# Filler transposes on the TensorEngine that bridge the wait for the weight gather, paced by the gather's semaphore

A Trainium2 kernel in raw Bass, reviewed for correctness before it was run.

## The reference

~~~python
import numpy as np
import jax
import jax.numpy as jnp
def _softmax(x, axis=-1):
    return jax.nn.softmax(x, axis=axis)
def _gelu(x):
    return jax.nn.gelu(x, approximate=True)
def _silu(x):
    return jax.nn.silu(x)
def _sigmoid(x):
    return jax.nn.sigmoid(x)
def _layernorm(x, axis=-1, eps=1e-05):
    m = jnp.mean(x, axis=axis, keepdims=True)
    v = jnp.var(x, axis=axis, keepdims=True)
    return (x - m) / jnp.sqrt(v + eps)
def _scatter_add(tgt, idx, src, axis=0):
    return tgt.at[idx].add(src)
def _segment_sum(src, seg, n):
    return jax.ops.segment_sum(src, seg, n)
kernel_name = 'mk_cond_resid_d2_seqx_r4_4a8c89'
def setup_inputs(seed: int=0):
    np.random.seed(seed)
    _w = jnp.asarray
    def _rec_inputs():
        import jax
        import jax.numpy as jnp
        _rk = jax.random.key(seed)
        x = -7.109e-05 + 0.9999 * jax.random.normal(jax.random.fold_in(_rk, 1), (128, 64, 512), jnp.float32)
        _lenS = 64 - jax.random.randint(jax.random.fold_in(_rk, 7), (128,), 0, max(1, 64 // 4) + 1, jnp.int32)
        _lenS2 = 64 - jax.random.randint(jax.random.fold_in(_rk, 8), (128,), 0, max(1, 64 // 4) + 1, jnp.int32)
        itok_B_0_7 = jax.random.randint(jax.random.fold_in(_rk, 11), (128,), 0, 8, jnp.int32)
        itok_B_1_198 = jax.random.randint(jax.random.fold_in(_rk, 12), (128,), 1, 199, jnp.int32)
        return (x, itok_B_0_7, itok_B_1_198)
    x, itok_B_0_7, itok_B_1_198 = _rec_inputs()
    def _L0_cond_setup():
        import jax, jax.numpy as jnp
        import numpy as np
        B, C, D, T, N_SUBJECTS = (128, 64, 64, 512, 8)
        key = jax.random.key(seed)
        kx, ks, kw = jax.random.split(key, 3)
        x = jax.random.normal(kx, (B, C, T), dtype=jnp.float32)
        subjects = jax.random.randint(ks, (B,), 0, N_SUBJECTS, dtype=jnp.int64)
        weights = jax.random.normal(kw, (N_SUBJECTS, C, D), dtype=jnp.float32) * (1.0 / C ** 0.5)
        return {'x': x, 'subjects': subjects, 'weights': weights}
    _L0_cond_all = _L0_cond_setup()
    _L0_cond_in = {k: v for k, v in _L0_cond_all.items() if k in ('weights',)}
    del _L0_cond_all
    def _L1_cond_setup():
        import jax, jax.numpy as jnp
        import numpy as np
        B, C, T = (128, 64, 512)
        S, D = (200, 64)
        key = jax.random.key(seed)
        k1, k2, k3 = jax.random.split(key, 3)
        x = jax.random.normal(k1, (B, C, T), dtype=jnp.float32)
        conditions = jax.random.randint(k2, (B,), 0, S, dtype=jnp.int64)
        weights = jax.random.normal(k3, (S, C, D), dtype=jnp.float32) / jnp.sqrt(jnp.float32(C))
        return {'x': x, 'conditions': conditions, 'weights': weights}
    _L1_cond_all = _L1_cond_setup()
    _L1_cond_in = {k: v for k, v in _L1_cond_all.items() if k in ('weights',)}
    del _L1_cond_all
    return {'x': x, 'itok_B_0_7': itok_B_0_7, 'itok_B_1_198': itok_B_1_198, 'L0_cond_weights': _L0_cond_in['weights'], 'L1_cond_weights': _L1_cond_in['weights']}
def reference(x, itok_B_0_7, itok_B_1_198, L0_cond_weights, L1_cond_weights):
    import jax
    import jax.numpy as jnp
    def _L0_cond_ref(x, subjects, weights):
        import jax, jax.numpy as jnp
        import numpy as np
        B, C, D, T, N_SUBJECTS = (128, 64, 64, 512, 8)
        w = weights[subjects]
        out = jnp.einsum('bct,bcd->bdt', x, w)
        return out
    def _L1_cond_ref(x, conditions, weights):
        import jax, jax.numpy as jnp
        import numpy as np
        B, C, T = (128, 64, 512)
        S, D = (200, 64)
        w = weights[conditions]
        return jnp.einsum('bct,bcd->bdt', x, w)
    x = x + _L0_cond_ref(x, itok_B_0_7, L0_cond_weights)
    x = x + _L1_cond_ref(x, itok_B_1_198, L1_cond_weights)
    return x
_drawn_inputs = setup_inputs
def setup_inputs(seed=0):
    import zlib
    import numpy as np
    out = dict(_drawn_inputs(seed))
    spreads = {}
    factors = {}
    for name, (base, spread) in spreads.items():
        noise = np.random.default_rng([zlib.crc32(name.encode()), seed]).standard_normal(out[name].shape)
        drawn = base * np.exp(spread * noise) if base else spread * noise
        out[name] = jnp.asarray(drawn.astype(out[name].dtype))
    for name, factor in factors.items():
        out[name] = (out[name] * factor).astype(out[name].dtype)
    return out
~~~

## The kernel before

This version passed the check below.

~~~python
import concourse.bass as bass
from concourse import mybir
from contextlib import ExitStack
def kernel_body(
    nc: bass.Bass,
    x_dram: bass.AP,
    subject_dram: bass.AP,
    cond_dram: bass.AP,
    w0_dram: bass.AP,
    w1_dram: bass.AP,
    out_dram: bass.AP,
):
    fp32 = mybir.dt.float32
    i32 = mybir.dt.int32
    ALU = mybir.AluOpType
    B, C, T = x_dram.shape
    S0 = w0_dram.shape[0]
    P = 2 * C
    J = 2
    Q = C // J
    SLOT = 4
    SLOTS = B // SLOT
    UNIT = 2 * SLOT
    UNITS = B // UNIT
    BANK = 512
    assert B == P and T == BANK and UNIT * C == BANK
    ROWS = S0 * C // P
    BLOCKS = [(0, 1), (1, 1)] + [(v, 2) for v in range(2, UNITS, 2)]
    M_COLUMNS = 4
    M_RING = 8
    M_BANKS = [6, 4] + [6] * 7
    Y_RING = 3
    TURN = 4
    TURNS = C // TURN
    W1_RING = 6
    EARLY = 2
    POOL = mybir.EngineType.Pool
    DVE = mybir.EngineType.DVE
    HALVES = [slice(0, C), slice(C, P)]
    QUARTERS = [slice(r * Q, (r + 1) * Q) for r in range(SLOT)]
    x_view = x_dram.rearrange("(s b) (p j) t -> (b p) s (j t)", b=SLOT, j=J)
    out_view = out_dram.rearrange("(s b) (q i) t -> (b q) s (i t)", b=SLOT, i=J)
    ctx = ExitStack()
    with ctx:
        def sb(name, shape, dt):
            return ctx.enter_context(nc.sbuf_tensor(name, shape, dt))
        def sem(name):
            return ctx.enter_context(nc.semaphore(name))
        xy = sb("xy", [P, SLOTS, J * T], fp32)
        w0_rows = sb("w0_rows", [P, ROWS, C], fp32)
        w0t = sb("w0t", [P, S0 * C], fp32)
        w1_rows = sb("w1_rows", [B, C, C], fp32)
        w1 = sb("w1", [P, UNITS * SLOT, C], fp32)
        w0b = sb("w0b", [P, UNITS * SLOT, C], fp32)
        m_diag = sb("m_diag", [P, 2, M_RING, J, P], fp32)
        ident = sb("ident", [P, P], fp32)
        mask = sb("mask", [P, 2], fp32)
        cond = sb("cond", [B, 1], i32)
        subjects = sb("subjects", [1, B], i32)
        psum = ctx.enter_context(nc.psum_tensor("psum", [P, 8, BANK], fp32))
        w0_psum = psum[0:C, 7, :]
        s_cond = sem("s_cond")
        s_subjects = sem("s_subjects")
        s_w0_rows = sem("s_w0_rows")
        s_gather = sem("s_gather")
        s_mask = sem("s_mask")
        s_zeros = sem("s_zeros")
        s_ident = sem("s_ident")
        s_w0_turned = sem("s_w0_turned")
        s_w0t = sem("s_w0t")
        s_w1_plus = sem("s_w1_plus")
        s_w1_turned = sem("s_w1_turned")
        s_w1_v = sem("s_w1_v")
        s_w1_s = sem("s_w1_s")
        s_w0b = sem("s_w0b")
        s_w0b_early = sem("s_w0b_early")
        s_m_psum = sem("s_m_psum")
        s_m_v = sem("s_m_v")
        s_m_s = sem("s_m_s")
        s_y_psum = sem("s_y_psum")
        s_y_v = sem("s_y_v")
        s_y_s = sem("s_y_s")
        s_x = [sem(f"s_x{n}") for n in range(UNITS)]
        s_out = [sem(f"s_out{n}") for n in range(UNITS)]
        block = ctx.enter_context(nc.Block())
        @block.sync
        def _(sp):
            def load(s, n):
                sp.dma_start(xy[:, s:s + n, :], x_view[:, s:s + n, :]).then_inc(s_x[s // 2], 16)
            sp.dma_start(cond[:, :], cond_dram.rearrange("(b o) -> b o", o=1)).then_inc(s_cond, 16)
            load(0, 2)
            load(2, 1)
            sp.wait_ge(s_w0b_early, EARLY * UNIT)
            load(3, 1)
            for v in range(2, UNITS):
                load(2 * v, 2)
            def store(s, n):
                sp.wait_ge(s_y_v, 2 * (s + n))
                sp.wait_ge(s_y_s, 2 * (s + n))
                sp.dma_start(out_view[:, s:s + n, :], xy[:, s:s + n, :]).then_inc(s_out[s // 2], 16)
            for v in range(UNITS - 1):
                store(2 * v, 2)
            store(SLOTS - 2, 1)
            store(SLOTS - 1, 1)
            for v in range(UNITS):
                sp.wait_ge(s_out[v], 32 if v == UNITS - 1 else 16)
        @block.gpsimd
        def _(pool):
            nc.gpsimd.memset(ident[:, :], 0.0).then_inc(s_zeros, 1)
            pool.wait_ge(s_zeros, 1)
            nc.gpsimd.affine_select(out=ident[:, :], in_=ident[:, :], compare_op=ALU.not_equal, fill=1.0,
                                    base=0, pattern=[[-1, P]], channel_multiplier=1).then_inc(s_ident, 1)
            pool.wait_ge(s_cond, 16)
            nc.gpsimd.indirect_dma_start(
                out=w1_rows[:, :, :].rearrange("b d e -> b (d e)"), out_offset=None,
                in_=w1_dram.rearrange("s d e -> s (d e)"),
                in_offset=bass.IndirectOffsetOnAxis(ap=cond[:, 0:1], axis=0)).then_inc(s_gather, 16)
            pool.wait_ge(s_subjects, 16)
            for first in range(EARLY * UNIT, B, 2 * UNIT):
                _, picked = nc.values_load_multi_w_load_instructions(
                    subjects[0:1, first:first + 2 * UNIT], engines=(POOL,), min_val=0, max_val=S0 - 1,
                    skip_runtime_bounds_check_because="subjects index the 8 matrices")
                if first == EARLY * UNIT:
                    pool.wait_ge(s_gather, 16)
                    pool.wait_ge(s_w0t, 4)
                for n in range(2 * UNIT):
                    v, odd, r = (first + n) // UNIT, n // SLOT % 2, n % SLOT
                    nc.gpsimd.tensor_copy(w0b[HALVES[odd], v * SLOT + r, :],
                                          w0t[HALVES[odd], bass.ds(picked[n] * C, C)]).then_inc(s_w0b, 1)
        @block.tensor
        def _(pe):
            pe.wait_ge(s_ident, 1)
            pe.wait_ge(s_w0_rows, 16)
            for z in range(ROWS):
                last = nc.tensor.transpose(w0_psum[:, z * P:(z + 1) * P], w0_rows[:, z, :], ident[:, :])
            last.then_inc(s_w0_turned, 1)
            pe.wait_ge(s_w1_plus, 1)
            for n in range(TURNS):
                if n >= W1_RING:
                    before = n - W1_RING
                    pe.wait_ge((s_w1_v, s_w1_s)[before % 2], 2 * (before // 2 + 1))
                for z in range(TURN):
                    last = nc.tensor.transpose(psum[0:C, n % W1_RING, z * B:(z + 1) * B],
                                               w1_rows[:, :, n * TURN + z], ident[:, :])
                last.then_inc(s_w1_turned, 1)
            def products(k):
                first, n = BLOCKS[k]
                if first + n <= EARLY:
                    pe.wait_ge(s_w0b_early, UNIT * (first + n))
                else:
                    pe.wait_ge(s_w0b, UNIT * (first + n - EARLY))
                if k >= 2:
                    pe.wait_ge(s_m_v, 2 * k)
                    pe.wait_ge(s_m_s, 2 * k)
                for v in range(first, first + n):
                    for j in range(J):
                        for r in range(SLOT):
                            for odd, rows in enumerate(HALVES):
                                at = (v % M_COLUMNS * J + j) * C
                                last = nc.tensor.matmul(psum[QUARTERS[r], M_BANKS[k] + odd, at:at + C],
                                                        w0b[rows, v * SLOT + r, j * Q:(j + 1) * Q],
                                                        w1[rows, v * SLOT + r, :], start=True, stop=True)
                last.then_inc(s_m_psum, 1)
            def apply(k):
                first, n = BLOCKS[k]
                pe.wait_ge(s_m_v, 2 * (k + 1))
                pe.wait_ge(s_m_s, 2 * (k + 1))
                for s in range(2 * first, 2 * (first + n)):
                    v, odd = s // 2, s % 2
                    pe.wait_ge(s_x[v], 32 if v == 1 else 16)
                    if s >= Y_RING:
                        pe.wait_ge(s_y_v, 2 * (s - Y_RING + 1))
                        pe.wait_ge(s_y_s, 2 * (s - Y_RING + 1))
                    for j in range(J):
                        for h, rows in enumerate(HALVES):
                            last = nc.tensor.matmul(psum[:, 2 * (s % Y_RING) + h, :],
                                                    m_diag[rows, odd, v % M_RING, j, :],
                                                    xy[rows, s, j * T:(j + 1) * T],
                                                    start=j == 0, stop=j == J - 1)
                    last.then_inc(s_y_psum, 1)
            pe.wait_ge(s_w1_v, TURNS)
            pe.wait_ge(s_w1_s, TURNS)
            products(0)
            for k in range(len(BLOCKS)):
                if k + 1 < len(BLOCKS):
                    products(k + 1)
                apply(k)
        def copy_w1(eng, copy, done, n):
            eng.wait_ge(s_w1_turned, n + 1)
            turned = psum[0:C, n % W1_RING, :].rearrange("q (k v o r) -> q o v r k", k=TURN, o=2, r=SLOT)
            for odd, rows in enumerate(HALVES):
                copy(w1[rows, :, n * TURN:(n + 1) * TURN].rearrange("q (v r) k -> q v r k", r=SLOT),
                     turned[:, odd, :, :, :]).then_inc(done, 1)
        def copy_m(eng, scale, done, odd, k):
            first, n = BLOCKS[k]
            eng.wait_ge(s_m_psum, k + 1)
            if first + n > M_RING:
                eng.wait_ge(s_y_psum, 2 * (first + n - M_RING))
            at = first % M_COLUMNS * J * C
            to = m_diag[:, odd, first % M_RING:first % M_RING + n, :, :].rearrange(
                "q v j (i b e) -> q b (v j) i e", i=J, b=2)
            for b in range(2):
                scale(to[:, b, :, :, :],
                      psum[:, M_BANKS[k] + odd, at:at + n * J * C].rearrange("q (w e i) -> q w i e", i=J, e=Q),
                      mask[:, b:b + 1]).then_inc(done, 1)
        def copy_y(eng, copy, done, i, s):
            eng.wait_ge(s_y_psum, s + 1)
            for h, rows in enumerate(HALVES):
                copy(xy[rows, s, i * T:(i + 1) * T], psum[HALVES[i], 2 * (s % Y_RING) + h, :]).then_inc(done, 1)
        def copies(eng, copy, scale, w1_done, m_done, y_done, odd):
            for n in range(odd, TURNS, 2):
                copy_w1(eng, copy, w1_done, n)
            eng.wait_ge(s_mask, 2 * SLOT)
            copy_m(eng, scale, m_done, odd, 0)
            copy_m(eng, scale, m_done, odd, 1)
            for k, (first, n) in enumerate(BLOCKS):
                for s in range(2 * first, 2 * (first + n)):
                    copy_y(eng, copy, y_done, odd, s)
                if k + 2 < len(BLOCKS):
                    copy_m(eng, scale, m_done, odd, k + 2)
        @block.vector
        def _(dve):
            for r, rows in enumerate(QUARTERS):
                for b in range(2):
                    nc.vector.memset(mask[rows, b:b + 1], 1.0 if b == r % 2 else 0.0).then_inc(s_mask, 1)
            dve.wait_ge(s_ident, 1)
            dve.wait_ge(s_subjects, 16)
            dve.wait_ge(s_w0_turned, 1)
            turned = w0_psum.rearrange("q (y j s k) -> q j s k y", y=J, j=J, s=S0)
            one = ident[0:C, 0:C].rearrange("q (o k y j) -> q j o k y", o=1, y=J, j=J)
            for rows in HALVES:
                for j in range(J):
                    nc.vector.tensor_tensor(
                        w0t[rows, :].rearrange("q (s j k y) -> q j s k y", s=S0, j=J, y=J)[:, j, :, :, :],
                        turned[:, j, :, :, :],
                        one[:, j, :, :, :].to_broadcast((C, S0, Q // J, J)), ALU.add).then_inc(s_w0t, 1)
            _, picked = nc.values_load_multi_w_load_instructions(
                subjects[0:1, 0:EARLY * UNIT], engines=(DVE,), min_val=0, max_val=S0 - 1,
                skip_runtime_bounds_check_because="subjects index the 8 matrices")
            dve.wait_ge(s_w0t, 4)
            for n in range(EARLY * UNIT):
                v, odd, r = n // UNIT, n // SLOT % 2, n % SLOT
                nc.vector.tensor_copy(w0b[HALVES[odd], v * SLOT + r, :],
                                      w0t[HALVES[odd], bass.ds(picked[n] * C, C)]).then_inc(s_w0b_early, 1)
            dve.wait_ge(s_gather, 16)
            diagonal = w1_rows[:, :, :].rearrange("b d e -> b (d e)")[:, ::C + 1]
            nc.vector.tensor_scalar_add(diagonal, diagonal, 1.0).then_inc(s_w1_plus, 1)
            copies(dve, nc.vector.tensor_copy, nc.vector.tensor_scalar_mul, s_w1_v, s_m_v, s_y_v, 0)
        @block.scalar
        def _(act):
            act.dma_start(w0_rows[:, :, :], w0_dram.rearrange("s (k j) d -> (s k) j d", j=ROWS)
                          ).then_inc(s_w0_rows, 16)
            act.dma_start(subjects[:, :], subject_dram.rearrange("(o b) -> o b", o=1)).then_inc(s_subjects, 16)
            copies(act, nc.scalar.copy, nc.scalar.mul, s_w1_s, s_m_s, s_y_s, 1)
_INS = ['x', 'itok_B_0_7', 'itok_B_1_198', 'L0_cond_weights', 'L1_cond_weights']
_OUTS = [((128, 64, 512), 'float32')]
def kernel(**inputs):
    import numpy as _np
    import concourse.bacc as _bacc
    from concourse import mybir as _mybir
    from concourse.bass_utils import run_bass_kernel_spmd as _run
    nc = _bacc.Bacc("TRN2", target_bir_lowering=False, num_devices=1)
    arrays, args = {}, []
    for name in _INS:
        a = _np.ascontiguousarray(inputs[name])
        arrays[f"in_{name}_dram"] = a
        args.append(nc.dram_tensor(f"in_{name}_dram", a.shape, _mybir.dt.from_np(a.dtype), kind="ExternalInput").ap())
    for i, (shape, dtype) in enumerate(_OUTS):
        dt = _mybir.dt.from_np(_np.dtype(dtype))
        args.append(nc.dram_tensor(f"out_{i}_dram", shape, dt, kind="ExternalOutput").ap())
    kernel_body(nc, *args)
    r = _run(nc, [arrays], core_ids=[0])
    got = tuple(r.results[0][f"out_{i}_dram"] for i in range(len(_OUTS)))
    return got[0]
~~~

## The change

The TensorEngine would otherwise idle between the turn of the first weight table and the arrival of the gathered second weights, and its clock would fall back to the slow rate. The change fills the gap with transposes of `w0_rows` into PSUM banks that nothing uses yet. A first run of `WARM` transposes covers the time before the gather lands. Short bursts then follow the gather's progress through `WARM_PARTS`, so that the array is warm when `s_w1_plus` arrives and little filler is still queued.

~~~diff
--- before.py
+++ after.py
@@ -33,8 +33,10 @@
     TURN = 4
     TURNS = C // TURN
     W1_RING = 6
     EARLY = 2
+    WARM = 34
+    WARM_PARTS = [(1, 6), (5, 4), (9, 4), (12, 3), (15, 2)]
     POOL = mybir.EngineType.Pool
     DVE = mybir.EngineType.DVE
     HALVES = [slice(0, C), slice(C, P)]
     QUARTERS = [slice(r * Q, (r + 1) * Q) for r in range(SLOT)]
@@ -133,8 +135,15 @@
             pe.wait_ge(s_w0_rows, 16)
             for z in range(ROWS):
                 last = nc.tensor.transpose(w0_psum[:, z * P:(z + 1) * P], w0_rows[:, z, :], ident[:, :])
             last.then_inc(s_w0_turned, 1)
+            def warm(n):
+                for z in range(n):
+                    nc.tensor.transpose(psum[0:C, z % W1_RING, 0:P], w0_rows[:, z % ROWS, :], ident[:, :])
+            warm(WARM)
+            for parts, n in WARM_PARTS:
+                pe.wait_ge(s_gather, parts)
+                warm(n)
             pe.wait_ge(s_w1_plus, 1)
             for n in range(TURNS):
                 if n >= W1_RING:
                     before = n - W1_RING
~~~

## The check

The check is the build for the chip, then a run in the instruction-level simulator with its race detector on. The run must end, and the outputs must be finite and agree with the reference within bounds. The ways it can end:

A. it passes
B. a data race: two accesses to the same memory (SBUF, PSUM or DRAM) that nothing orders, a PSUM bank conflict among them
C. a semaphore race: a wait that different increments can meet, or an increment or clear that is not ordered with a wait and can change what the wait sees
D. deadlock or hang: instructions wait on each other for ever, whether the build finds the cycle, the simulator stops, or the run times out
E. NaN or inf turns up in an output or on the way
F. wrong values: finite, but they differ from the reference by more than the check allows
G. a read of memory that was never written or still holds another tile's data, or an access out of bounds
H. the build refuses the kernel: no space, an operand or instruction that the hardware rules do not allow, or a check of the builder such as low-precision accumulation
I. the chip stops the program with an error

## The review, before the run

The change touches only the PE stream: 34 filler transposes, five waits on `s_gather`, and 6+4+4+3+2 = 19 more transposes.

**Operands.** `warm` reads `w0_rows[:, z % ROWS, :]` with ROWS = 8*64/128 = 4, so the index stays in 0..3. The DMA into `w0_rows` is covered by `pe.wait_ge(s_w0_rows, 16)` and nothing rewrites the buffer. `ident` is covered by `pe.wait_ge(s_ident, 1)`, and DVE only reads it. The shapes match the transposes already present: [128, 64] in, [64, 128] out, fp32. Safe.

**PSUM writes.** The target is `psum[0:C, z % W1_RING, 0:P]`, which is banks 0 to 5 and 512 of the 2048 bytes in each. DVE reads `w0_psum` in bank 7 at this time, so no bank is shared. The first readers of banks 0 to 5 are `copy_w1`, behind `eng.wait_ge(s_w1_turned, n + 1)`. That increment comes after all filler in PE program order. Safe.

**Overwrite by the real transposes.** The w1 transposes write the same banks from the same engine, and matmuls complete in program order. The kernel already relies on this where the j=0 and j=1 matmuls of `apply` hit one bank with no semaphore between them. Each w1 turn rewrites all four 128-column pieces, so no filler value survives into `w1`. Safe.

**Names and counts.** `last.then_inc(s_w0_turned, 1)` stays before the filler, so DVE is not delayed. `warm` neither rebinds `last` nor increments anything. All counts on `s_w1_turned`, `s_m_psum` and `s_y_psum` are unchanged.

**Liveness.** The gather waits only for `s_cond` and Pool's own setup, never for PE. `s_gather` ends at 16, so every threshold in 1, 5, 9, 12, 15 is reached. No cycle.

**Data order on `w1_rows`.** PE first reads it after `pe.wait_ge(s_w1_plus, 1)`. DVE raises that after its own `dve.wait_ge(s_gather, 16)`. The partial waits guard no data, so no value can change. Numerics are untouched.

**The semaphore waits.** `pe.wait_ge(s_gather, parts)` deserves the least trust. `s_gather` has one producer, `indirect_dma_start(...).then_inc(s_gather, 16)`, issued from Pool. The Trainium skill's page "DMA: Bandwidth & Descriptors" says such a DMA raises its semaphore through sixteen independent +1 writes, one per DMA engine, in no fixed order. It adds that only the full 16 carries a meaning.

A wait for 16 needs all sixteen increments, so its set is unique. A wait for 1 can be met by any one of sixteen, a wait for 5 by any five, and a wait for 15 by any fifteen. None of the five thresholds names a definite event. The old kernel never did this: every DMA wait in it is the full total for its semaphore, 16 for one DMA and 32 for two (`s_x[1]`, `s_out[15]`).

A detector that requires each wait to be met by a determined set of increments would reject `pe.wait_ge(s_gather, 1)`, even though only dead work depends on it. If the detector treats the DMA's 16 as one event, the wait is determined and the version passes, since everything else closes.

The skew between thresholds and burst sizes only makes sense if the count rises in steps. That is exactly the case in which the waits are ambiguous.

**Chances.** A 41%, B 3%, C 48%, D 2%, E 0.5%, F 0.5%, G 1%, H 3%, I 1%.

Forecast: C

## The result

The version failed with a semaphore race.

~~~text
SemaphoreRace: PE (I-1322) waits for semaphore $103 s_gather >= 1, which can be met part-way through Pool (I-148) (incremented it to 16): on hardware the wait may pass before all of it has landed.
~~~

## The repair

A later version passed the same check. Against the failing version:

~~~diff
--- before.py
+++ after.py
@@ -34,8 +34,8 @@
     TURNS = C // TURN
     W1_RING = 6
     EARLY = 2
-    WARM = 34
-    WARM_PARTS = [(1, 6), (5, 4), (9, 4), (12, 3), (15, 2)]
+    TICKS = 18
+    WARM = 3
     POOL = mybir.EngineType.Pool
     DVE = mybir.EngineType.DVE
     HALVES = [slice(0, C), slice(C, P)]
@@ -66,6 +66,7 @@
         s_w0_rows = sem("s_w0_rows")
         s_gather = sem("s_gather")
         s_mask = sem("s_mask")
+        s_tick = sem("s_tick")
         s_zeros = sem("s_zeros")
         s_ident = sem("s_ident")
         s_w0_turned = sem("s_w0_turned")
@@ -136,13 +137,10 @@
             for z in range(ROWS):
                 last = nc.tensor.transpose(w0_psum[:, z * P:(z + 1) * P], w0_rows[:, z, :], ident[:, :])
             last.then_inc(s_w0_turned, 1)
-            def warm(n):
-                for z in range(n):
-                    nc.tensor.transpose(psum[0:C, z % W1_RING, 0:P], w0_rows[:, z % ROWS, :], ident[:, :])
-            warm(WARM)
-            for parts, n in WARM_PARTS:
-                pe.wait_ge(s_gather, parts)
-                warm(n)
+            for n in range(TICKS):
+                pe.wait_ge(s_tick, n + 1)
+                for z in range(WARM):
+                    nc.tensor.transpose(psum[0:C, z, 0:P], w0_rows[:, z, :], ident[:, :])
             pe.wait_ge(s_w1_plus, 1)
             for n in range(TURNS):
                 if n >= W1_RING:
@@ -260,6 +258,11 @@
             act.dma_start(w0_rows[:, :, :], w0_dram.rearrange("s (k j) d -> (s k) j d", j=ROWS)
                           ).then_inc(s_w0_rows, 16)
             act.dma_start(subjects[:, :], subject_dram.rearrange("(o b) -> o b", o=1)).then_inc(s_subjects, 16)
+            act.wait_ge(s_w0_rows, 16)
+            for n in range(TICKS):
+                if n >= 1:
+                    act.wait_ge(s_tick, n)
+                nc.scalar.copy(w1[:, 0:ROWS, :], w0_rows[:, :, :]).then_inc(s_tick, 1)
             copies(act, nc.scalar.copy, nc.scalar.mul, s_w1_s, s_m_s, s_y_s, 1)
 _INS = ['x', 'itok_B_0_7', 'itok_B_1_198', 'L0_cond_weights', 'L1_cond_weights']
 _OUTS = [((128, 64, 512), 'float32')]
~~~

## Which parts matter

Each of these was run through the same check:

- only the part of the repair at lines 69 to 69 (from `s_zeros = sem("s_zeros")`) of the failing version: failed with a semaphore race, as before
- the repair without its part at lines 263 to 263 (from `copies(act, nc.scalar.copy, nc.scalar.mul, s_w1_s, s_m_s, s_y_s, 1)`) of the failing version: deadlocked ("DeadlockException: Deadlock detected! / simulate(): machine quiescent with 64 timeline(s) still parked — deadlock: /   core 0 I-1288: parked on DeviceAcquire { device: Engine { engine: PE, component: WAIT_STAGE }, role: OTHER, parts: DeviceParts { mask: 65535, mode: 0 } }")

## Why

The fault is in these PE lines:

`for parts, n in WARM_PARTS:`
`    pe.wait_ge(s_gather, parts)`

`WARM_PARTS` gives the thresholds 1, 5, 9, 12 and 15. The only producer of `s_gather` is the Pool instruction `nc.gpsimd.indirect_dma_start(...)` with `.then_inc(s_gather, 16)`. It issues once and takes the semaphore from 0 to 16.

All five thresholds fall strictly inside that one increment. The Trainium skill's page "DMA: Bandwidth & Descriptors" says that a DMA issued from Pool raises its semaphore by one from each of sixteen DMA engines that finish independently. An intermediate value therefore does not say which bytes have landed.

The message names a PE wait on `s_gather >= 1`, "which can be met part-way through Pool (I-148) (incremented it to 16)". Only the first trip of the `WARM_PARTS` loop waits for 1, so that is the reported wait. The message names no other wait. The same rule fits 5, 9, 12 and 15, but no run shows them reported. The waits for 16 in the Pool and DVE streams need the whole increment, and the earlier kernel passed with them.

The repair removes the fault in its PE hunk, which deletes the `s_gather` waits. PE now executes `pe.wait_ge(s_tick, n + 1)`. `s_tick` is raised by 1 by each ACT copy, and `act.wait_ge(s_tick, n)` keeps each copy after the one before it. The wait for n + 1 is then met by a definite set of whole increments. This cures the fault: no wait sits inside a DMA's increment any more. Pacing now follows ACT's copies instead of the gather's progress.

The run of parts agrees:

- The declaration `s_tick = sem("s_tick")` alone leaves the `s_gather` waits in place, and it failed with the same race.
- Without the ACT part, the run deadlocked. In code order, PE turns `w0_rows`, then reaches `pe.wait_ge(s_tick, n + 1)` at n = 0, and only later reaches the transposes that raise `s_w1_turned`. With the ACT lines left out, nothing in the kernel increments `s_tick`, so PE stays there. The `copy_w1` waits on `s_w1_turned` in ACT and DVE then cannot be met. The ACT lines are there to feed the new waits; they do not touch `s_gather`.

The ACT copies write `w1[:, 0:ROWS, :]` as dead data. PE waits for all 18 ticks before `s_w1_turned` can rise, so `copy_w1` overwrites them in order. `WARM` falling from 34 to 3, and the bank index becoming `z`, have nothing to do with the race. Total filler goes from 34 + 19 = 53 transposes to 18 * 3 = 54.

A smaller cure would be to delete the five `s_gather` waits and keep a plain `warm(53)` (not run). Raising every threshold to 16 would also remove the partial waits (not run), but would put all nineteen of the paced transposes after the gather.

The evidence does not settle whether either version keeps the array warm, nor whether `act.wait_ge(s_tick, n)` is needed to pass.

## On a chip

On a chip the partial waits could pass at varying moments, since by the skill's DMA page the sixteen increments arrive independently, but this kernel's values would not suffer. The code shows why: the filler reads only `w0_rows` and `ident`, writes PSUM that the w1 turns rewrite, and the first PE read of `w1_rows` stands behind `s_w1_plus`, which DVE raises after a full wait for 16. Only timing would vary; the same wait in front of a read of `w1_rows` could return stale bytes.

## The review in hindsight

The review named the cause and chose the right letter, at 48% against 41% for passing. The deciding step was to set each threshold beside the single producer and the full total: "None of the five thresholds names a definite event." It backed this with the observation that every DMA wait in the earlier kernel is the full total for its semaphore.

Its case for a pass rested on one condition about the tool, which was not met: "If the detector treats the DMA's 16 as one event, the wait is determined and the version passes". The tool does name one instruction that incremented the semaphore to 16, and it objects precisely because the threshold lies inside that increment.

The 16 belongs to one instruction, but the tool treats it as landing in parts. The review had itself written that only the full 16 carries a meaning. That sentence applied directly to the five numbers in `WARM_PARTS` and left less room for a pass.

No run contradicts the closing of the other suspicions. The repaired version passed with like filler in banks 0 to 2, and the message shows `s_gather` reaching 16. No passing run had filler in banks 3 to 5, so that part rests on the code.

## What to carry to other kernels

When a change adds a wait on a DMA's semaphore, compare the threshold with the running totals of whole DMA increments: 16, 32 and so on. A threshold that falls inside one DMA's increment is rejected here even when only dead work follows it. A threshold equal to a running total still needs a second look where two DMAs on one semaphore are in flight together, since parts of both can make up a 16. To pace filler work, one way that passed here is a semaphore that an engine instruction raises by 1; it says nothing about the DMA's data. Make sure the producer is in the program, because a wait without it deadlocks.
